# A change to a kernel

A Trainium2 kernel in raw Bass. Each change is traced through the code before it is run; then its result is given, and at the end why.

## The inputs

From the reference program:

~~~python
kernel_name = 'mk_xattn_ffn_d2_seqx_r4_5bd88a'
~~~

The reference program's inputs, by name, type and shape:

~~~text
x: float32 [4, 1024, 256]
ctx_768: float32 [4, 64, 192]
L0_xattn_w_q: float32 [256, 1024]
L0_xattn_w_kv: float32 [192, 2048]
L0_xattn_w_out: float32 [1024, 256]
L0_xattn_b_out: float32 [256]
L0_ffn_w_gate: float32 [768, 256]
L0_ffn_w_up: float32 [768, 256]
L0_ffn_w_down: float32 [256, 768]
L1_xattn_Wq: float32 [256, 1024]
L1_xattn_Wk: float32 [192, 1024]
L1_xattn_Wv: float32 [192, 1024]
L1_xattn_Wo: float32 [1024, 256]
L1_xattn_bo: float32 [256]
L1_xattn_q_down: float32 [256, 32]
L1_xattn_q_up: float32 [32, 1024]
L1_xattn_q_alpha: float32 [1]
L1_xattn_k_down: float32 [192, 32]
L1_xattn_k_up: float32 [32, 1024]
L1_xattn_k_alpha: float32 [1]
L1_xattn_v_down: float32 [192, 32]
L1_xattn_v_up: float32 [32, 1024]
L1_xattn_v_alpha: float32 [1]
L1_xattn_o_down: float32 [1024, 32]
L1_xattn_o_up: float32 [32, 256]
L1_xattn_o_alpha: float32 [1]
L1_xattn_Wk_ipa: float32 [192, 1024]
L1_xattn_Wv_ipa: float32 [192, 1024]
L1_ffn_Wr: float32 [256, 8]
L1_ffn_br: float32 [8]
L1_ffn_W1: float32 [8, 256, 1024]
L1_ffn_b1: float32 [8, 1024]
L1_ffn_W2: float32 [8, 1024, 256]
L1_ffn_b2: float32 [8, 256]
~~~

## The kernel

This version passes the check below. Parts that the changes do not touch are left out, as marked.

~~~python
from contextlib import ExitStack
import concourse.bass as bass
from concourse import mybir
F32 = mybir.dt.float32
I16 = mybir.dt.int16
I32 = mybir.dt.int32
U16 = mybir.dt.uint16
U32 = mybir.dt.uint32
F16 = mybir.dt.float16
ALU = mybir.AluOpType
ACT = mybir.ActivationFunctionType
AX = mybir.AxisListType
RMAX = bass.bass_isa.ReduceOp.max
P = 128
B, S, D = 4, 1024, 256
T = B * S
NT = T // P
DT = D // P
KV, C = 64, 192
C1 = C - P
H, HD = 16, 64
INNER = H * HD
NP = INNER // P
IPA = 4
RANK = 32
FF, QB = 768, 32
FT = FF // P
CH = 512
NC = T // CH
# ... lines 30 to 39 stand in the diff
P_SCALE = 32768.0
MAGIC = 12582912.0
QACT = 32767.0
class Scope:
    taken = []
    def __init__(self, nc, tag):
        self.nc, self.tag, self.ctx = nc, tag, ExitStack()
    def __enter__(self):
        self.ctx.__enter__()
        return self
    def __exit__(self, *a):
        return self.ctx.__exit__(*a)
    def sb(self, name, shape, dt=F32):
        return self.ctx.enter_context(self.nc.sbuf_tensor(f"{self.tag}_{name}", shape, dt))
    def ps(self, name, shape, dt=F32):
        return self.ctx.enter_context(self.nc.psum_tensor(f"{self.tag}_{name}", shape, dt))
    def sem(self, name):
        sem = self.ctx.enter_context(self.nc.semaphore(f"{self.tag}_{name}"))
        self.taken.append(sem)
        return sem
# ... lines 60 to 68 left out
def need(eng, sem, n):
    if not (isinstance(n, int) and n <= 0):
        eng.wait_ge(sem, n)
def in_steps(eng, n, lead, lag, step):
    for k in range(-lead, 4):
        step(k, k % 2)
    with eng.Fori(2, n // 2 - 2, 1) as i:
        for j in range(2):
            step(2 * i + j, j)
    for k in range(n - 4, n + lag):
        step(k, k % 2)
def there(t, n):
    return not isinstance(t, int) or 0 <= t < n
def load(nc, ctx_in, ident, ctxT):
    with Scope(nc, "ld") as s:
        crow = s.sb("crow", [P, 2, C])
        pT = s.ps("pT", [P, 4, P])
        cin = s.sem("cin")
        idz, idr, ctx_t = s.sem("idz"), s.sem("idr"), s.sem("ctx_t")
        block = s.block()
        @block.sync
        def _(sp):
            sp.dma_start(crow[:, :, :], ctx_in.rearrange("(r b) k c -> (b k) r c", r=2)).then_inc(cin, 16)
        @block.gpsimd
        def _(pool):
            nc.gpsimd.memset(ident[:, :], 0.0).then_inc(idz, 1)
            pool.wait_ge(idz, 1)
            nc.gpsimd.affine_select(out=ident[:, :], in_=ident[:, :], compare_op=ALU.not_equal, fill=1.0,
                                    base=0, pattern=[[-1, P]], channel_multiplier=1).then_inc(idr, 1)
        @block.tensor
        def _(pe):
            pe.wait_ge(idr, 1)
            pe.wait_ge(cin, 16)
            for r in range(2):
                nc.tensor.transpose(pT[:, 2 * r, :], crow[:, r, 0:P], ident[:, :])
                last = nc.tensor.transpose(pT[0:C1, 2 * r + 1, :], crow[:, r, P:C], ident[:, :])
            last.then_inc(ctx_t, 1)
        @block.vector
        def _(dve):
            dve.wait_ge(ctx_t, 1)
            for r in range(2):
                nc.vector.tensor_copy(ctxT[:, 0, r * P:(r + 1) * P], pT[:, 2 * r, :])
                nc.vector.tensor_copy(ctxT[0:C1, 1, r * P:(r + 1) * P], pT[0:C1, 2 * r + 1, :])
def prepare_attention(nc, tag, w, ctxT, ident, M, VW, unscale, x=None, x_res=None, stats=None, x_in=()):
    lora = "q_down" in w
    RING = 6
    with Scope(nc, tag) as s:
# ... lines 116 to 120 left out
        if lora:
            wki, wvi = (s.sb(n, [P, 2, INNER]) for n in ("wki", "wvi"))
            down = s.sb("down", [P, 3, 2, RANK])
            odown = s.sb("odown", [P, NP, RANK])
            up = s.sb("up", [RANK, INNER])
# ... lines 126 to 130 left out
        ring = s.ps("ring", [P, RING, CH])
# ... lines 132 to 135 left out
        bound, scale = s.sb("bound", [P, 2]), s.sb("scale", [P, 2])
        block = s.block()
        first, second = [], []
# ... lines 139 to 157 left out
        def _(sp):
            for loads, sem in ((first, early), (second, late)):
                if lora and loads is second:
                    sp.dma_start(up[:, :], w["q_up"]).then_inc(up_in, 16)
                for dst, src in loads:
                    sp.dma_start(dst, src).then_inc(sem, 16)
            for g, sem in enumerate(x_in):
# ... lines 165 to 168 left out
            if lora:
                for n, key in enumerate(("k_up", "v_up")):
                    sp.wait_ge(used, n + 1)
                    sp.dma_start(up[:, :], w[key]).then_inc(up_in, 16)
# ... lines 173 to 179 left out
        def _(pe):
# ... lines 181 to 186 left out
            pe.wait_ge(early, 16 * len(first))
            if lora:
                for i in range(3):
# ... lines 190 to 206 left out
                    pe.sem_inc(used, 1)
# ... lines 208 to 227 left out
            for base, ipa in ((wk, wki if lora else None), (wv, wvi if lora else None)):
                if base is wv:
                    pe.wait_ge(late, 16 * len(second))
                for j in range(NP):
                    b = bank()
                    parts = [(base, 0, KV - IPA), (ipa, KV - IPA, KV)] if lora else [(base, 0, KV)]
# ... lines 234 to 256 left out
        def _(dve):
# ... lines 258 to 262 left out
            dve.wait_ge(early, 16 * len(first))
            if lora:
                nc.vector.tensor_scalar(alpha_r[:, :], alpha[:, :], 1.0 / RANK, None, ALU.mult).then_inc(alpha_s, 1)
                dve.wait_ge(alpha_s, 1)
                for i, wt in enumerate((wq, wk, wv)):
# ... lines 268 to 275 left out
                    for t in range(2):
                        m = rows["qkv"[i]][t]
                        for c in range(2):
                            b = bank()
                            part = wt[0:m, t, c * CH:(c + 1) * CH]
                            nc.vector.scalar_tensor_tensor(out=part, in0=ring[0:m, b, :], scalar=alpha_r[0:m, i:i + 1],
                                                           in1=part, op0=ALU.mult, op1=ALU.add).then_inc(moved, 1)
# ... lines 283 to 285 left out
                for g in range(4):
                    b = bank()
                    part = wo[:, 2 * g:2 * g + 2, :]
                    nc.vector.scalar_tensor_tensor(out=part, in0=ring[:, b, :].rearrange("p (t n) -> p t n", t=2),
                                                   scalar=alpha_r[:, 3:4], in1=part,
                                                   op0=ALU.mult, op1=ALU.add).then_inc(moved, 1)
# ... lines 292 to 314 left out
            def then(ins):
                k[0] += 1
                ins.then_inc(chain, 1)
                dve.wait_ge(chain, k[0])
# ... lines 319 to 327 left out
            dve.sem_inc(sc_r, 1)
            m = 0
            for hi, lo, col in results:
# ... lines 331 to 333 left out
                nc.vector.scalar_tensor_tensor(out=lo, in0=ring[:, b, :].rearrange("p (b n) -> p b n", b=hi.shape[1]),
                                               scalar=scale[:, col:col + 1], in1=hi,
                                               op0=ALU.mult, op1=ALU.subtract).then_inc(moved, 1)
# ... lines 337 to 343 left out
        def _(act):
            act.wait_ge(sc_r, 1)
            for m, (hi, lo, col) in enumerate(results):
                act.wait_ge(made, steps_before + m + 1)
                b = (steps_before + m) % RING
                nc.scalar.activation(hi, ring[:, b, :].rearrange("p (b n) -> p b n", b=hi.shape[1]), ACT.Copy,
                                     scale=scale[:, col:col + 1]).then_inc(hi_r, 1)
def rstd_of(nc, tag, stats, mv, rstd, nmr=None):
    with Scope(nc, tag) as s:
# ... lines 353 to 356 left out
        def _(dve):
# ... lines 358 to 361 left out
            nc.vector.tensor_scalar(ve[:, :], mv[:, :, 1], EPS, None, ALU.add).then_inc(a, 1)
# ... lines 363 to 380 left out
def attention(nc, tag, groups, bias_in, x_res, mv, rstd, nmr, stats, ident, M, VW, unscale, experts_w=None, ssq=None):
# ... lines 382 to 384 left out
    with Scope(nc, tag) as s:
        xn = s.sb("xn", [P, 2, D])
        xnT_hi, xnT_lo = ([s.sb(f"xnT_{n}{j}", [P, DT, P], F16) for j in range(2)] for n in ("hi", "lo"))
# ... lines 388 to 391 left out
        pT_hi, pT_lo = ([s.sb(f"pT_{n}{j}", [P, NP, P], F16) for j in range(2)] for n in ("hi", "lo"))
        bias = s.sb("bias", [P, D])
# ... lines 394 to 396 left out
        ps_y = s.ps("ps_y", [P, CH])
# ... lines 398 to 411 left out
        def _(sp):
            sp.dma_start(bias[:, :], bias_in.unsqueeze(0).to_broadcast([P, D])).then_inc(bias_s, 16)
# ... lines 414 to 428 left out
        def _(pe):
# ... lines 430 to 436 left out
            def scores(t, j):
                pe.wait_ge(xhi_r, t + 1)
                pe.wait_ge(xlo_r, t + 1)
# ... lines 440 to 442 left out
                parts = [(xnT_hi[j], m[0]), (xnT_hi[j], m[1]), (xnT_lo[j], m[0])]
# ... lines 444 to 468 left out
            def step(k, j):
                if there(k + 3, NT):
                    scores(k + 3, (j + 3) % 2)
                if there(k + 4, NT):
                    turn_x(k + 4, j % 2)
                if there(k, NT):
                    turn_probs(k, j)
                if there(k - 1, NT):
                    output(k - 1, (j + 1) % 2)
            in_steps_by(nc.tensor, NT, 4, 1, NS, step)
        @block.scalar
        def _(act):
            def norm(t, j):
                need(act, xT_r, t - 1)
                nc.scalar.activation(xn[:, j, :], tile(x_res, t), ACT.Identity, bias=nmr[:, bass.ds(t, 1)],
                                     scale=rstd[:, bass.ds(t, 1)]).then_inc(xn_r, 1)
            def high_x(t, j):
                act.wait_ge(xT_r, t + 1)
                need(act, sc_r, t - 1)
                nc.scalar.mul(xnT_hi[j][:, :, :], turned(ps_xT), XN_SCALE).then_inc(xhi_r, 1)
# ... lines 489 to 492 left out
            def high_p(t, j):
                need(act, y_r, t - 1)
                for g in range(2):
                    act.wait_ge(pT_r, 2 * t + g + 1)
                    nc.scalar.mul(pT_hi[j][:, 4 * g:4 * g + 4, :], ps_p[:, 4 * g:4 * g + 4, :], P_SCALE).then_inc(phi_r, 1)
            def exps(t, j):
                act.wait_ge(sub_r, t + 1)
                nc.scalar.activation(sc[j][:, :, :], sc[j][:, :, :], ACT.Exp, scale=unscale[:, 0:1]).then_inc(exp_r, 1)
            def squares(t, j):
                act.wait_ge(half_in[j], 16 * (t // 2 + 1))
                act.sem_inc(arrived, 1)
                nc.scalar.activation(half[j][:, :], half[j][:, :], ACT.Square, accum_out=ssq[:, bass.ds(t, 1)]
                                     ).then_inc(ssq_r, 1)
            def step(k, j):
                if there(k + 4, NT):
                    norm(k + 4, j % 2)
                if there(k + 3, NT):
                    take_scores(k + 3, (j + 3) % NS)
                if there(k + 4, NT):
                    high_x(k + 4, j % 2)
                if there(k, NT):
                    high_p(k, j % 2)
                if there(k + 2, NT):
                    exps(k + 2, (j + 2) % NS)
                if experts_w and there(k, NT):
                    squares(k, j % 2)
            in_steps_by(nc.scalar, NT, 4, 0, NS, step)
        @block.vector
        def _(dve):
# ... lines 522 to 526 left out
            def rest_x(t, j):
                dve.wait_ge(xhi_r, t + 1)
                nc.vector.scalar_tensor_tensor(out=xnT_lo[j][:, :, :], in0=turned(ps_xT), scalar=XN_SCALE,
                                               in1=xnT_hi[j][:, :, :], op0=ALU.mult, op1=ALU.subtract).then_inc(xlo_r, 1)
            def rest_p(t, j):
                for g in range(2):
                    dve.wait_ge(phi_r, 2 * t + g + 1)
                    nc.vector.scalar_tensor_tensor(out=pT_lo[j][:, 4 * g:4 * g + 4, :], in0=ps_p[:, 4 * g:4 * g + 4, :],
                                                   scalar=P_SCALE, in1=pT_hi[j][:, 4 * g:4 * g + 4, :],
                                                   op0=ALU.mult, op1=ALU.subtract).then_inc(plo_r, 1)
# ... lines 537 to 544 left out
            def residual(t):
                dve.wait_ge(y_r, t + 1)
                dve.wait_ge(xb_r, t + 1)
                nc.vector.scalar_tensor_tensor(out=tile(x_res, t), in0=ps_y[:, 0:D], scalar=unscale[:, 1:2],
                                               in1=tile(x_res, t), op0=ALU.mult, op1=ALU.add).then_inc(res_r, 1)
# ... lines 550 to 552 left out
            def step(k, j):
                if there(k - 2, NT):
                    residual(k - 2)
                if there(k + 1, NT):
                    sums(k + 1, (j + 1) % NS)
                if there(k - 2, NT):
                    statistics(k - 2)
                if there(k + 1, NT):
                    inverses(k + 1, (j + 1) % NS)
                if there(k + 3, NT):
                    maxima(k + 3, (j + 3) % NS)
                if there(k + 4, NT):
                    rest_x(k + 4, j % 2)
                if there(k, NT):
                    rest_p(k, j % 2)
            in_steps_by(nc.vector, NT, 4, 2, NS, step)
        @block.gpsimd
        def _(pool):
# ... lines 571 to 575 left out
            def subtract(t, j):
# ... lines 577 to 581 left out
            def add_bias(t):
                pool.wait_ge(xn_r, t + 1)
                nc.gpsimd.tensor_tensor(tile(x_res, t), tile(x_res, t), bias[:, :], ALU.add).then_inc(xb_r, 1)
            def step(k, j):
                if there(k + 1, NT):
                    normalise(k + 1, (j + 1) % NS)
                if there(k + 3, NT):
                    subtract(k + 3, (j + 3) % NS)
                if there(k + 4, NT):
                    add_bias(k + 4)
            pool.wait_ge(bias_s, 16)
            in_steps_by(nc.gpsimd, NT, 4, 0, NS, step)
def quantise_weights(nc, w_gate, w_up, w_down, WgT, WuT, WdT, ident):
    NB = FF * D // (P * QB)
    with Scope(nc, "qw") as s:
        w = [s.sb(f"w{i}", [P, NB, QB]) for i in range(3)]
        am, sc, rs = s.sb("am", [P, NB]), s.sb("sc", [P, NB]), s.sb("rs", [P, NB])
        ring = s.ps("ring", [P, 4, CH])
# ... lines 600 to 608 left out
        def _(dve):
            n = [0]
            def then(ins):
                n[0] += 1
                ins.then_inc(c, 1)
                dve.wait_ge(c, n[0])
            for i in range(3):
# ... lines 616 to 623 left out
                nc.vector.tensor_tensor(wi, wi, sc[:, :].unsqueeze(2).to_broadcast(per), ALU.mult).then_inc(ready, 1)
            m = 0
            for i, dst in enumerate((WgT, WuT)):
                for g in range(3):
                    m += 1
                    dve.wait_ge(made, m)
                    nc.vector.tensor_copy(dst[:, :, 2 * g * P:(2 * g + 2) * P],
                                          ring[:, (m - 1) % 4, :].rearrange("p (d n) -> p d n", d=DT)).then_inc(moved, 1)
# ... lines 632 to 653 left out
def quantise_input(nc, x_res, mv, rstd, scale_x, xqT, ident):
    TC = CH // P
    with Scope(nc, "qx") as s:
        xn = [s.sb(f"xn{j}", [P, TC, D]) for j in range(2)]
        am, top, gm, inv = s.sb("am", [P, NC]), s.sb("top", [P, 1]), s.sb("gm", [P, 1]), s.sb("inv", [P, 1])
        ps = [s.ps(f"ps{j}", [P, DT, CH]) for j in range(2)]
        c, xn_r, am_r, top_r, gm_r, t_r, e_r, m_r = (
            s.sem(n) for n in ("c", "xn_r", "am_r", "top_r", "gm_r", "t_r", "e_r", "m_r"))
        block = s.block()
        @block.vector
        def _(dve):
# ... lines 665 to 688 left out
            for n in range(4):
                part = xqT[:, :, n * (T // 4):(n + 1) * (T // 4)]
                nc.vector.tensor_scalar(part, part, inv[:, 0:1], MAGIC, ALU.mult, ALU.add).then_inc(m_r, 1)
# ... lines 692 to 700 left out
        def _(pe):
            def turn(g, j):
# ... lines 703 to 708 left out
                last.then_inc(t_r, 1)
# ... lines 710 to 715 left out
        def _(act):
            with nc.scalar.Fori(0, NC // 2, 1) as i:
                for j in range(2):
                    act.wait_ge(t_r, 2 * i + j + 1)
                    nc.scalar.copy(xqT[:, :, bass.ds((2 * i + j) * CH, CH)], ps[j][:, :, :]).then_inc(e_r, 1)
def gated_mlp(nc, x_res, stats, scale_x, xqT, WgT, WuT, WdT, up_dram, gate):
# ... lines 722 to 724 left out
    with Scope(nc, "gm") as s:
# ... lines 726 to 734 left out
        with Scope(nc, "gu") as z:
# ... lines 736 to 766 left out
            def _(act):
                with nc.scalar.Fori(0, NC, 1) as k:
                    for o in range(FT):
                        act.wait_ge(g_mm, FT * k + o + 1)
                        nc.scalar.activation(gate[:, bass.ds((FT * k + o) * CH, CH)], bank[o][:, :], ACT.Copy,
                                             scale=scale_x[:, 0:1]).then_inc(g_ev, 1)
                def up_half(k, h, first):
# ... lines 774 to 776 left out
                    for i in range(HF):
                        act.wait_ge(u_mm, FT * k + h * HF + i + 1)
                        nc.scalar.activation(stg[h][:, i * CH:(i + 1) * CH], bank[h * HF + i][:, :], ACT.Copy,
                                             scale=scale_x[:, 0:1]).then_inc(u_ev, 1)
                def sigmoid(u, h):
                    act.wait_ge(gq_r, u + 1)
                    nc.scalar.activation(unit(u), gq[h][:, :], ACT.Sigmoid, scale=sc[:, SG:SG + 1]).then_inc(sig_r, 1)
# ... lines 784 to 866 left out
        with Scope(nc, "go") as z:
# ... lines 868 to 882 left out
            def _(act):
                def up_levels(k, h, first):
# ... lines 885 to 888 left out
                    nc.scalar.activation(uf[h], stg[h][:, :], ACT.Copy, scale=sc[:, IU:IU + 1],
                                         bias=MAGIC).then_inc(um_r, 1)
                    act.wait_ge(um_r, u + 1)
                    nc.scalar.activation(uf[h], uf[h], ACT.Copy, bias=-MAGIC).then_inc(uq_r, 1)
# ... lines 893 to 937 left out
        with Scope(nc, "gd") as z:
# ... lines 939 to 948 left out
            def _(act):
                with nc.scalar.Fori(0, NT // 2, 1) as i:
                    for j in range(2):
                        act.wait_ge(ev, 2 * i + j + 1)
                        nc.scalar.copy(tile(x_res, 2 * i + j), new[j]).then_inc(new_c, 1)
            @block.vector
            def _(dve):
                def levels(k, j, first):
                    if not first:
                        dve.wait_ge(mm, TC * (k - 1))
                    nc.vector.tensor_scalar(lv[j], gate[:, bass.ds(k * FT * CH, FT * CH)].rearrange("p (o n) -> p o n", o=FT),
                                            sc[:, IG:IG + 1], MAGIC, ALU.mult, ALU.add).then_inc(o_mg, 1)
                    dve.wait_ge(o_mg, k + 1)
                    nc.vector.tensor_scalar(lv[j], lv[j], MAGIC, None, ALU.subtract).then_inc(o_lv, 1)
                def residual(k, i, first=False):
# ... lines 964 to 967 left out
                    nc.vector.scalar_tensor_tensor(out=new[j], in0=bank[j][:, 0:D], scalar=sc[:, 7:8],
                                                   in1=tile(x_res, t), op0=ALU.mult, op1=ALU.add).then_inc(ev, 1)
# ... lines 970 to 1006 left out
def route(nc, w, b1T, x_res, mv, rstd, ident, w1, w2, ssq, unscale, xs, acc, table):
    TK = 8
# ... lines 1009 to 1011 left out
    with Scope(nc, "rt") as s:
# ... lines 1013 to 1024 left out
        run = s.sb("run", [P, E])
# ... lines 1026 to 1028 left out
        meta = s.sb("meta", [P, TK, 2, 2])
# ... lines 1030 to 1040 left out
        pad = s.sb("pad", [P, ROW])
        ntf, nti, jump = s.sb("ntf", [P, E]), s.sb("nti", [P, E], I32), s.sb("jump", [P, E])
# ... lines 1043 to 1045 left out
        tf = s.sb("tf", [P, 2, NTL])
        cnt = s.sb("cnt", [P, E], I32)
        ps_t = [s.ps(f"ps_t{j}", [P, CH]) for j in range(2)]
        ps_r = [s.ps(f"ps_r{j}", [P, CH]) for j in range(2)]
        ps_c = [s.ps(f"ps_c{j}", [P, CH]) for j in range(2)]
        (r_in, cst, xn_r, t_r, xt_r, sc_mm, sc_r, c, e_r, d_r, b1_t, b1_c, ind_r, rank_mm, cnt_r, padded,
         pay0, pay1, meta_r, acc_in) = (s.sem(n) for n in (
# ... lines 1053 to 1055 left out
        begun, arrived = s.sem("begun"), s.sem("arrived")
# ... lines 1057 to 1061 left out
        def tile(buf, t):
            return buf[:, bass.ds(t, 1), :].rearrange("p a d -> p (a d)")
        def split_half(part, e, m, h):
            return (w1, w2)[m][part][:, bass.ds(e, 1), h * (WN // 2):(h + 1) * (WN // 2)].rearrange("p a n -> p (a n)")
        def walk(eng, tile_step, chunk_step, all_counted=None):
# ... lines 1067 to 1069 left out
            with eng.Fori(1, NK, 1) as c:
# ... lines 1071 to 1078 left out
        def _(sp):
            sp.dma_start(wr[:, :, :], w["L1_ffn_Wr"].rearrange("(t p) e -> p t e", p=P)).then_inc(r_in, 16)
            sp.dma_start(brb[:, :], w["L1_ffn_br"].unsqueeze(0).to_broadcast([P, E])).then_inc(r_in, 16)
            sp.dma_start(b1r[:, :], w["L1_ffn_b1"].rearrange("e (t p) -> (e t) p", p=P)).then_inc(r_in, 16)
            def load_matrix(e, m):
                src = (w["L1_ffn_W1"], w["L1_ffn_W2"])[m]
                rows = src.shape[1] // 2
                for h in range(2):
                    q = 4 * e + 2 * m + h
                    need(sp, wlo_r, q - 3)
                    sp.dma_start(stage[2 * m + h][:, :].rearrange("p (t n) -> p t n", n=src.shape[2]),
                                 src[bass.ds(e, 1), h * rows:(h + 1) * rows, :].rearrange("o (t p) n -> p (o t) n", p=P)
                                 ).then_inc(half_in[2 * m + h], 16)
            for j in range(2):
                load_matrix(0, j)
            with nc.sync.Fori(1, 2, 1) as e:
                for j in range(2):
                    load_matrix(e, j)
            for g in range(B):
                sp.dma_start(acc[g * S:(g + 1) * S, :].rearrange("(p t) d -> p t d", p=P),
                             x_res[:, g * NT // B:(g + 1) * NT // B, :]).then_inc(acc_in, 16)
            with nc.sync.Fori(2, E, 1) as e:
                for j in range(2):
# ... lines 1102 to 1113 stand in the diff
            g = nc.gpsimd
            pool.wait_ge(bm_r, 1)
            g.partition_all_reduce(bmr[:, :, :], bm[:, :, :], P, RMAX).then_inc(bmr_r, 1)
            g.iota(eid[:, :], pattern=[[1, E]], base=0, channel_multiplier=0,
                   allow_small_or_imprecise_dtypes=True).then_inc(cst, 1)
            g.iota(base[:, :], pattern=[[CAP, E]], base=0, channel_multiplier=0,
                   allow_small_or_imprecise_dtypes=True).then_inc(cst, 1)
            g.iota(tid[:, :], pattern=[[1, NTL]], base=0, channel_multiplier=0,
                   allow_small_or_imprecise_dtypes=True).then_inc(cst, 1)
            g.iota(tok[:, :].bitcast(I32), pattern=[[S, B], [1, NT // B]], base=0, channel_multiplier=NT // B).then_inc(cst, 1)
            g.memset(ones[:, :], 1.0).then_inc(cst, 1)
            g.memset(pad[:, 0:ROW - 1], 0.0).then_inc(cst, 1)
            g.iota(pad[:, ROW - 1:ROW].bitcast(I32), pattern=[[0, 1]], base=T, channel_multiplier=1).then_inc(cst, 1)
# ... lines 1127 to 1130 left out
            g.memset(run[:, :], 0.0).then_inc(cst, 1)
            last_row = g.to_reg(E * CAP - 1)
            def send(t, j):
                pool.wait_ge(meta_r, t + 1)
                pool.wait_ge(pay0, t + 1)
                pool.wait_ge(pay1, t + 1)
                pool.sem_inc(begun, 1)
                for k in range(2):
                    g.indirect_dma_start(out=xs[:, :], out_offset=bass.IndirectOffsetOnAxis(ap=row_i[j][:, k:k + 1], axis=0),
                                         in_=pay[j][:, k, :], in_offset=None, bounds_check=last_row,
                                         oob_is_err=True).then_inc(sent[j], 16)
            with g.Fori(0, NT // NB, 1) as i:
# ... lines 1143 to 1147 left out
        def _(pe):
            pe.wait_ge(r_in, 48)
            nc.tensor.transpose(ps_r[0][:, 0:E * HT], b1r[:, :], ident[0:E * HT, 0:E * HT]).then_inc(b1_t, 1)
            pe.wait_ge(b1_c, 1)
            def turn(t, j):
                pe.wait_ge(xn_r, t + 1)
                need(pe, xt_r, t - 1)
                for d in range(DT):
                    last = nc.tensor.transpose(ps_t[j][:, d * P:(d + 1) * P], xn[:, j, d * P:(d + 1) * P], ident[:, :])
                last.then_inc(t_r, 1)
# ... lines 1158 to 1176 left out
        def _(act):
            def copy(t, j):
                act.wait_ge(t_r, t + 1)
                need(act, sc_mm, t - 1)
                nc.scalar.copy(xt[j][:, :, :], ps_t[j][:, 0:D].rearrange("p (d n) -> p d n", d=DT)).then_inc(xt_r, 1)
            def hi(e, m, h):
                act.wait_ge(half_in[2 * m + h], 16 * (e + 1))
                act.sem_inc(arrived, 1)
                nc.scalar.activation(split_half(0, e, m, h), stage[2 * m + h][:, :], ACT.Copy,
                                     scale=wsc[:, m, bass.ds(e, 1)]).then_inc(whi_r, 1)
# ... lines 1187 to 1202 left out
        def _(dve):
# ... lines 1204 to 1211 left out
            def score(t, i):
                dve.wait_ge(sc_mm, t + 1)
                v.tensor_tensor(scores[:, i, :], ps_r[i % 2][:, 0:E], brb[:, :], ALU.add).then_inc(sc_r, 1)
            dve.wait_ge(b1_t, 1)
            v.tensor_copy(b1T[:, :], ps_r[0][:, 0:E * HT]).then_inc(b1_c, 1)
# ... lines 1217 to 1222 left out
            def then(ins):
                n[0] += 1
                ins.then_inc(c, 1)
                dve.wait_ge(c, n[0])
# ... lines 1227 to 1244 left out
            def lo(e, m, h):
                dve.wait_ge(whi_r, 4 * e + 2 * m + h + 1)
                v.scalar_tensor_tensor(out=split_half(1, e, m, h), in0=stage[2 * m + h][:, :],
                                       scalar=wsc[:, m, bass.ds(e, 1)], in1=split_half(0, e, m, h),
                                       op0=ALU.mult, op1=ALU.subtract).then_inc(wlo_r, 1)
            def rows(t, i):
# ... lines 1251 to 1255 left out
                v.tensor_copy(row_i[j][:, :], pos[:, i, :]).then_inc(meta_r, 1)
# ... lines 1257 to 1266 left out
            def chunk_step(c):
# ... lines 1268 to 1271 left out
                def then(ins):
                    k[0] += 1
                    ins.then_inc(link, 1)
                    dve.wait_ge(link, LINKS * c + k[0])
                    dve.sem_inc(linked, 1)
                dve.sem_inc(linked, 1)
# ... lines 1278 to 1280 left out
                v.tensor_tensor(wt[:, 0, :], top[:, :, 1], top[:, :, 0], ALU.subtract).then_inc(d_r, 1)
# ... lines 1282 to 1286 left out
                for n in range(2):
                    last = v.tensor_tensor(oh[:, n, :, :], idf[:, :, n].unsqueeze(2).to_broadcast([P, TK, E]),
                                           eid[:, :].unsqueeze(1).to_broadcast([P, TK, E]), ALU.is_equal)
                then(last)
                v.tensor_tensor(ind[:, :, :], oh[:, 0, :, :], oh[:, 1, :, :], ALU.add).then_inc(ind_r, 1)
                dve.wait_ge(e_r, c + 1)
                dve.sem_inc(linked, 1)
                then(v.tensor_scalar(wt[:, 0, :], wt[:, 1, :], 1.0, None, ALU.add))
                then(v.reciprocal(meta[:, :, 0, 0], wt[:, 0, :]))
                v.tensor_tensor(meta[:, :, 1, 0], wt[:, 1, :], meta[:, :, 0, 0], ALU.mult)
                for n in range(2):
                    v.tensor_copy(meta[:, :, n, 1].bitcast(U32), tok[:, bass.ds(TK * c, TK)])
                dve.wait_ge(rank_mm, 2 * (c + 1))
                dve.sem_inc(linked, 1)
                then(v.tensor_copy(tot[:, :, :], ps_c[1][:, 0:TK * E].rearrange("p (t e) -> p t e", e=E)))
                for e in range(E):
                    last = v.tensor_tensor_scan(incl[:, :, e], ones[:, 0:TK], tot[:, :, e], run[:, e:e + 1],
                                                ALU.mult, ALU.add)
                then(last)
                v.tensor_copy(run[:, :], incl[:, TK - 1, :])
                then(v.tensor_tensor(tot[:, :, :], incl[:, :, :], tot[:, :, :], ALU.subtract))
                then(v.tensor_tensor(tot[:, :, :], ps_c[0][:, 0:TK * E].rearrange("p (t e) -> p t e", e=E), tot[:, :, :],
                                     ALU.add))
                then(v.tensor_tensor(tot[:, :, :], tot[:, :, :], base[:, :].unsqueeze(1).to_broadcast([P, TK, E]), ALU.add))
                for n in range(2):
                    last = v.tensor_tensor(oh[:, n, :, :], oh[:, n, :, :], tot[:, :, :], ALU.mult)
                then(last)
                for n in range(2):
                    last = v.tensor_reduce(posf[:, :, n], oh[:, n, :, :], AX.X, ALU.add)
                then(last)
                then(v.tensor_copy(pos[:, :, :], posf[:, :, :]))
                assert k[0] <= LINKS
                dve.sem_inc(link, LINKS - k[0]) if k[0] < LINKS else None
                if not (isinstance(c, int) and c == 0):
# ... lines 1321 to 1475 stand in the diff
                nc.vector.tensor_copy(hT_hi[j][:, :, :], hT[:, :, :]).then_inc(hhi_r, 1)
                dve.wait_ge(hhi_r, i + 1)
                nc.vector.tensor_tensor(hT_lo[j][:, :, :], hT[:, :, :], hT_hi[j][:, :, :], ALU.subtract).then_inc(hlo_r, 1)
            def weigh(i, j):
                e = look_up(nc.vector, 1, i, E - 1)
# ... lines 1481 to 1523 stand in the diff
        ov = out.rearrange("b s d -> (b s) d")
        block = s.block()
        @block.sync
        def _(sp):
            for g in range(4):
                sp.dma_start(ov[g * T // 4:(g + 1) * T // 4, :], acc[g * T // 4:(g + 1) * T // 4, :]).then_inc(stored, 16)
            sp.wait_ge(stored, 16 * 4)
def program(nc, w, out):
    Scope.taken.clear()
    with Scope(nc, "main") as s:
        x_res = s.sb("x_res", [P, NT, D])
        mv, rstd = s.sb("mv", [P, NT, 2]), s.sb("rstd", [P, NT])
        nmr = s.sb("nmr", [P, NT])
        stats = s.sb("stats", [P, NT, 6])
        ident = s.sb("ident", [P, P])
# ... lines 1539 to 1541 left out
        load(nc, w["ctx_768"], ident, ctxT)
# ... lines 1543 to 1548 left out
        def cross(layer, weights, groups, bias):
            with Scope(nc, f"c{layer}") as z:
                M = [z.sb(f"M{i}", [P, DT, B, INNER], F16) for i in range(2)]
                VW = [z.sb(f"VW{i}", [P, B, NP, D], F16) for i in range(2)]
                unscale = z.sb("unscale", [P, 2])
                if layer == 0:
                    prepare_attention(nc, "pa0", weights, ctxT, ident, M, VW, unscale, w["x"], x_res, stats, x_in)
                else:
                    prepare_attention(nc, "pa1", weights, ctxT, ident, M, VW, unscale)
                rstd_of(nc, f"r{layer}", stats, mv, rstd, nmr)
                attention(nc, f"at{layer}", groups, bias, x_res, mv, rstd, nmr, stats, ident, M, VW, unscale,
# ... lines 1560 to 1562 left out
        with Scope(nc, "f") as z:
            WgT, WuT = z.sb("WgT", [P, DT, FF]), z.sb("WuT", [P, DT, FF])
            WdT = z.sb("WdT", [P, FT, D])
            xqT = z.sb("xqT", [P, DT, T])
            scale_x = z.sb("scale_x", [P, 1])
            quantise_weights(nc, w["L0_ffn_w_gate"], w["L0_ffn_w_up"], w["L0_ffn_w_down"], WgT, WuT, WdT, ident)
            rstd_of(nc, "r2", stats, mv, rstd)
            quantise_input(nc, x_res, mv, rstd, scale_x, xqT, ident)
            gate = z.sb("gate", [P, NC * FT * CH])
            up_dram = nc.dram_tensor("up_scratch", (2 * NC, P, FT // 2 * CH), F32, kind="Internal").ap()
            gated_mlp(nc, x_res, stats, scale_x, xqT, WgT, WuT, WdT, up_dram, gate)
        clear_semaphores(nc, Scope.taken)
        cross(1, l1, [(0, KV - IPA), (KV - IPA, KV)], w["L1_xattn_bo"])
        with Scope(nc, "e") as z:
            w1 = [z.sb(f"w1_{n}", [P, E, WN], F16) for n in ("hi", "lo")]
            w2 = [z.sb(f"w2_{n}", [P, E, WN], F16) for n in ("hi", "lo")]
# ... lines 1579 to 1589 stand in the diff
    import concourse.bacc as bacc
    from concourse.bass_utils import run_bass_kernel_spmd
    nc = bacc.Bacc("TRN2", target_bir_lowering=False, num_devices=1)
    arrays, aps = {}, {}
    for name, a in inputs.items():
        a = np.ascontiguousarray(a)
        arrays[f"in_{name}"] = a
        aps[name] = nc.dram_tensor(f"in_{name}", a.shape, mybir.dt.from_np(a.dtype), kind="ExternalInput").ap()
    out = nc.dram_tensor("out_0", (B, S, D), F32, kind="ExternalOutput").ap()
    program(nc, aps, out)
    r = run_bass_kernel_spmd(nc, [arrays], core_ids=[0])
    return r.results[0]["out_0"]
~~~

## The check

Each version is built for the chip and then run in the instruction-level simulator with its race detector on. The run must end, and the outputs must be finite and agree with the reference within bounds. A version can fail by a data race, a semaphore race, a deadlock, NaN or inf, wrong values, a read of memory that it has not written, or a refusal by the build. The simulator fills memory that was never written with NaN and refuses most reads of bytes that still belong to an earlier tile.

## Change 1, to the kernel above

~~~diff
--- before.py
+++ after.py
@@ -30,10 +30,10 @@
 E, HID = 8, 1024
 HT = HID // P
 WN = D * HID // P
-CAP = T + P
+TR = 2 * P
+CAP = T + TR
 ROW = D + 2
-NTL = (2 * T + E * (P - 1)) // P + 1
-NTL += NTL % 2
+NTL = (2 * T + E * (TR - 1)) // TR
 EPS = 1e-5
 EXPONENT = 0x7F800000
 XN_SCALE = 1024.0
@@ -1102,12 +1102,14 @@
                     load_matrix(e, j)
             sp.wait_ge(cst, CONSTS)
             sp.dma_start(acc[T:T + P, :], pad[:, 0:D]).then_inc(acc_in, 16)
-            sp.dma_start(xs[E * CAP:E * CAP + P, :], pad[:, :]).then_inc(padded, 16)
+            for q in range(TR // P):
+                sp.dma_start(xs[E * CAP + q * P:E * CAP + (q + 1) * P, :], pad[:, :]).then_inc(padded, 16)
             sp.wait_ge(cnt_r, 1)
             for e in range(E):
                 n = nc.sync.value_load(cnt[0:1, e:e + 1], min_val=0, max_val=T)
-                sp.dma_start(xs[bass.ds(n + e * CAP, P), :], pad[:, :]).then_inc(padded, 16)
-            sp.wait_ge(padded, 16 * (E + 1))
+                for q in range(TR // P):
+                    sp.dma_start(xs[bass.ds(n + (e * CAP + q * P), P), :], pad[:, :]).then_inc(padded, 16)
+            sp.wait_ge(padded, 16 * (E + 1) * (TR // P))
             sp.wait_ge(acc_in, 16 * 5)
         @block.gpsimd
         def _(pool):
@@ -1321,155 +1323,146 @@
                     for j in range(NB):
                         dve.wait_ge(sent[j], 32 * TK // NB * c)
             walk(v, tile_step, chunk_step, lambda: v.tensor_copy(cnt[:, :], run[:, :]).then_inc(cnt_r, 1))
-            then(v.tensor_scalar(nti[:, :], run[:, :], float(P - 1), None, ALU.add))
-            then(v.tensor_scalar(nti[:, :], nti[:, :], 7, None, ALU.logical_shift_right))
+            then(v.tensor_scalar(nti[:, :], run[:, :], float(TR - 1), None, ALU.add))
+            then(v.tensor_scalar(nti[:, :], nti[:, :], 8, None, ALU.logical_shift_right))
             then(v.tensor_copy(ntf[:, :], nti[:, :]))
             then(v.tensor_tensor_scan(cum[:, :], ones[:, 0:E], ntf[:, :], 0.0, ALU.mult, ALU.add))
-            v.tensor_scalar(jump[:, :], ntf[:, :], -1.0, float(CAP // P), ALU.mult, ALU.add)
+            v.tensor_scalar(jump[:, :], ntf[:, :], -1.0, float(CAP // TR), ALU.mult, ALU.add)
             then(v.tensor_tensor(ge[:, :, :], tid[:, :].unsqueeze(2).to_broadcast([P, NTL, E]),
                                  cum[:, :].unsqueeze(1).to_broadcast([P, NTL, E]), ALU.is_ge))
             then(v.tensor_reduce(tf[:, 1, :], ge[:, :, :], AX.X, ALU.add))
             then(v.tensor_tensor(ge[:, :, :], ge[:, :, :], jump[:, :].unsqueeze(1).to_broadcast([P, NTL, E]), ALU.mult))
             then(v.tensor_reduce(tf[:, 0, :], ge[:, :, :], AX.X, ALU.add))
             then(v.tensor_tensor(tf[:, 0, :], tf[:, 0, :], tid[:, :], ALU.add))
-            v.tensor_scalar(table[:, 0, :], tf[:, 0, :], float(E * CAP // P), None, ALU.min)
+            v.tensor_scalar(table[:, 0, :], tf[:, 0, :], float(E * CAP // TR), None, ALU.min)
             v.tensor_scalar(table[:, 1, :], tf[:, 1, :], float(E - 1), None, ALU.min)
-def experts(nc, b2, b1T, w1, w2, unscale, ident, xs, acc, table):
+def experts(nc, b2, b1T, x_res, w1, w2, unscale, ident, xs, acc, table):
+    Q = TR // P
     with Scope(nc, "ex") as s:
-        row = [s.sb(f"row{j}", [P, ROW]) for j in range(2)]
-        meta = [s.sb(f"meta{j}", [P, 2]) for j in range(2)]
-        mt = [s.sb(f"mt{j}", [P, 2]) for j in range(2)]
-        xT = s.sb("xT", [P, DT, P])
-        xT_hi, xT_lo = ([s.sb(f"xT_{n}{j}", [P, DT, P], F16) for j in range(2)] for n in ("hi", "lo"))
-        h = [s.sb(f"h{j}", [P, HID]) for j in range(2)]
-        hT = s.sb("hT", [P, HT, P])
-        hT_hi, hT_lo = ([s.sb(f"hT_{n}{j}", [P, HT, P], F16) for j in range(2)] for n in ("hi", "lo"))
-        yb = [s.sb(f"yb{j}", [P, D]) for j in range(2)]
-        yo = [s.sb(f"yo{j}", [P, D]) for j in range(2)]
-        b2s = s.sb("b2s", [P, E, D])
-        ps_t = s.ps("ps_t", [P, CH])
-        ps_h = [s.ps(f"ps_h{j}", [P, HID]) for j in range(2)]
-        ps_u = s.ps("ps_u", [P, HT, P])
-        ps_y = s.ps("ps_y", [P, CH])
-        b2_in, t_r, xf_r, xhi_r, xlo_r, h_mm, h_r, u_r, hf_r, hhi_r, hlo_r, y_mm, meta_r, mt_r, yb_r, yo_r, added = (
-            s.sem(n) for n in ("b2_in", "t_r", "xf_r", "xhi_r", "xlo_r", "h_mm", "h_r", "u_r", "hf_r", "hhi_r", "hlo_r",
+        row = [s.sb(f"row{j}", [P, Q, ROW]) for j in range(2)]
+        meta = [s.sb(f"meta{j}", [P, Q, 2]) for j in range(2)]
+        mt = [s.sb(f"mt{j}", [P, Q, 2]) for j in range(2)]
+        xT_hi, xT_lo = ([s.sb(f"xT_{n}{j}", [P, DT, TR], F16) for j in range(2)] for n in ("hi", "lo"))
+        hT = s.sb("hT", [P, HT, TR])
+        hT_hi, hT_lo = ([s.sb(f"hT_{n}{j}", [P, HT, TR], F16) for j in range(2)] for n in ("hi", "lo"))
+        yb = s.sb("yb", [P, Q, D])
+        yo = [s.sb(f"yo{j}", [P, Q, D]) for j in range(2)]
+        b2s = x_res[:, 0:E, :]
+        ps_t = s.ps("ps_t", [P, DT, TR])
+        ps_h = s.ps("ps_h", [P, HT, TR])
+        ps_y = [s.ps(f"ps_y{j}", [P, Q, D]) for j in range(2)]
+        b2_in, t_r, xhi_r, xlo_r, h_mm, hf_r, hhi_r, hlo_r, y_mm, meta_r, mt_r, yb_r, yo_r, added = (
+            s.sem(n) for n in ("b2_in", "t_r", "xhi_r", "xlo_r", "h_mm", "hf_r", "hhi_r", "hlo_r",
                                "y_mm", "meta_r", "mt_r", "yb_r", "yo_r", "added"))
         row_in = [s.sem(f"row_in{j}") for j in range(2)]
         begun, turned = s.sem("begun"), s.sem("turned")
         block = s.block()
         def look_up(eng, what, i, top):
             return eng.value_load(table[0:1, what, bass.ds(i, 1)], min_val=0, max_val=top)
-        def flat(ps):
-            return ps[:, 0:D].rearrange("p (d n) -> p d n", d=DT)
+        def in_pairs(eng, lead, lag, step):
+            odd = NTL % 2
+            for k in range(-lead, 4 + odd):
+                step(k, k % 2)
+            with eng.Fori(2, NTL // 2 - 2, 1) as i:
+                for j in range(2):
+                    step(2 * i + (j + odd), (j + odd) % 2)
+            for k in range(NTL - 4, NTL + lag):
+                step(k, k % 2)
         @block.sync
         def _(sp):
-            def load(i, j, first):
-                r = look_up(nc.sync, 0, i, E * CAP // P)
-                if not first:
-                    sp.wait_ge(t_r, i - 1)
-                    sp.wait_ge(meta_r, i - 1)
-                sp.dma_start(row[j][:, :], xs[bass.ds(r * P, P), :]).then_inc(row_in[j], 16)
-            load(0, 0, True)
-            load(1, 1, True)
-            sp.dma_start(b2s[:, :, :], b2.unsqueeze(0).to_broadcast([P, E, D])).then_inc(b2_in, 16)
-            with nc.sync.Fori(1, NTL // 2, 1) as m:
-                for j in range(2):
-                    load(2 * m + j, j, False)
+            def load(i, j):
+                r = look_up(nc.sync, 0, i, E * CAP // TR)
+                need(sp, t_r, i - 1)
+                need(sp, meta_r, i - 1)
+                sp.dma_start(row[j][:, :, :], xs[bass.ds(r * TR, TR), :].rearrange("(q p) d -> p q d", p=P)
+                             ).then_inc(row_in[j], 16)
+            def step(k, j):
+                if there(k + 3, NTL):
+                    load(k + 3, (j + 1) % 2)
+            load(0, 0)
+            sp.dma_start(b2s, b2.unsqueeze(0).to_broadcast([P, E, D])).then_inc(b2_in, 16)
+            in_pairs(nc.sync, 2, 0, step)
         @block.tensor
         def _(pe):
             def turn_x(i, j):
                 pe.wait_ge(row_in[j], 16 * (i // 2 + 1))
-                need(pe, xf_r, i)
-                need(pe, xhi_r, i)
+                need(pe, xlo_r, i)
                 for d in range(DT):
-                    last = nc.tensor.transpose(ps_t[:, d * P:(d + 1) * P], row[j][:, d * P:(d + 1) * P], ident[:, :])
+                    for q in range(Q):
+                        last = nc.tensor.transpose(ps_t[:, d, q * P:(q + 1) * P], row[j][:, q, d * P:(d + 1) * P], ident[:, :])
                 last.then_inc(t_r, 1)
             def up(i, j):
                 e = look_up(nc.tensor, 1, i, E - 1)
-                need(pe, xhi_r, i + 1)
-                need(pe, xlo_r, i + 1)
-                need(pe, h_r, i - 1)
+                pe.wait_ge(xhi_r, i + 1)
+                pe.wait_ge(xlo_r, i + 1)
                 whi, wlo = (x[:, :, :].rearrange("p e n -> p (e n)") for x in w1)
-                parts = [(xT_hi[j], whi), (xT_hi[j], wlo), (xT_lo[j], whi)]
-                for c in range(2):
-                    for n, (d, (a, b)) in enumerate((d, p) for d in range(DT) for p in parts):
-                        last = nc.tensor.matmul(ps_h[j][:, c * CH:(c + 1) * CH], a[:, d, :],
-                                                b[:, bass.ds(e * WN + d * HID + c * CH, CH)],
-                                                start=(n == 0), stop=(n == 3 * DT - 1))
-                last.then_inc(h_mm, 1)
-            def turn_h(i, j):
-                need(pe, h_r, i + 1)
                 for g in range(2):
                     need(pe, hf_r, 2 * (i - 1) + g + 1)
                     for n in range(4 * g, 4 * g + 4):
-                        last = nc.tensor.transpose(ps_u[:, n, :], h[j][:, n * P:(n + 1) * P], ident[:, :])
-                    last.then_inc(u_r, 1)
+                        m = 0
+                        for d in range(DT):
+                            for a, b in ((whi, xT_hi[j]), (whi, xT_lo[j]), (wlo, xT_hi[j])):
+                                last = nc.tensor.matmul(ps_h[:, n, :], a[:, bass.ds(e * WN + d * HID + n * P, P)], b[:, d, :],
+                                                        start=(m == 0), stop=(m == 3 * DT - 1))
+                                m += 1
+                    last.then_inc(h_mm, 1)
             def down(i, j):
                 e = look_up(nc.tensor, 1, i, E - 1)
-                need(pe, hhi_r, i + 1)
-                need(pe, hlo_r, i + 1)
-                need(pe, yb_r, i)
+                pe.wait_ge(hhi_r, i + 1)
+                pe.wait_ge(hlo_r, i + 1)
+                need(pe, yb_r, i - 1)
                 whi, wlo = (x[:, :, :].rearrange("p e n -> p (e n)") for x in w2)
-                for n in range(HT):
-                    for m, (a, b) in enumerate(((hT_hi[j], whi), (hT_hi[j], wlo), (hT_lo[j], whi))):
-                        last = nc.tensor.matmul(ps_y[:, 0:D], a[:, n, :], b[:, bass.ds(e * WN + n * D, D)],
-                                                start=(n == 0 and m == 0), stop=(n == HT - 1 and m == 2))
+                for q in range(Q):
+                    for n in range(HT):
+                        for m, (a, b) in enumerate(((hT_hi[j], whi), (hT_hi[j], wlo), (hT_lo[j], whi))):
+                            last = nc.tensor.matmul(ps_y[j][:, q, :], a[:, n, q * P:(q + 1) * P],
+                                                    b[:, bass.ds(e * WN + n * D, D)],
+                                                    start=(n == 0 and m == 0), stop=(n == HT - 1 and m == 2))
                 last.then_inc(y_mm, 1)
             def step(k, j):
                 if there(k + 1, NTL):
-                    up(k + 1, 1 - j)
+                    up(k + 1, (j + 1) % 2)
                 if there(k + 2, NTL):
                     turn_x(k + 2, j)
                 if there(k, NTL):
-                    turn_h(k, j)
-                if there(k - 1, NTL):
-                    down(k - 1, 1 - j)
-            in_steps(nc.tensor, NTL, 2, 1, step)
+                    down(k, j)
+            in_pairs(nc.tensor, 2, 0, step)
         @block.scalar
         def _(act):
-            def split_x(i, j):
+            def high_x(i, j):
                 act.wait_ge(t_r, i + 1)
-                need(act, xlo_r, i)
-                nc.scalar.mul(xT[:, :, :], flat(ps_t), XN_SCALE).then_inc(xf_r, 1)
-                need(act, h_mm, i - 1)
-                nc.scalar.mul(xT_hi[j][:, :, :], flat(ps_t), XN_SCALE).then_inc(xhi_r, 1)
+                need(act, h_mm, 2 * (i - 1))
+                nc.scalar.mul(xT_hi[j][:, :, :], ps_t[:, :, :], XN_SCALE).then_inc(xhi_r, 1)
             def relu(i, j):
                 e = look_up(nc.scalar, 1, i, E - 1)
-                need(act, hlo_r, i)
                 for g in range(2):
-                    act.wait_ge(u_r, 2 * i + g + 1)
+                    act.wait_ge(h_mm, 2 * i + g + 1)
+                    need(act, hlo_r, i)
                     act.sem_inc(turned, 1)
                     for n in range(4 * g, 4 * g + 4):
-                        last = nc.scalar.activation(hT[:, n, :], ps_u[:, n, :], ACT.Relu,
-                                                    bias=b1T[:, bass.ds(e * HT + n, 1)])
+                        last = nc.scalar.activation(hT[:, n, :], ps_h[:, n, :], ACT.Relu,
+                                                    bias=b1T[:, bass.ds(e * HT + n, 1)], scale=unscale[:, 0, bass.ds(e, 1)])
                     last.then_inc(hf_r, 1)
             def step(k, j):
+                if there(k + 1, NTL):
+                    relu(k + 1, (j + 1) % 2)
                 if there(k + 2, NTL):
-                    split_x(k + 2, j)
-                if there(k, NTL):
-                    relu(k, j)
-            in_steps(nc.scalar, NTL, 2, 0, step)
+                    high_x(k + 2, j)
+            in_pairs(nc.scalar, 2, 0, step)
         @block.vector
         def _(dve):
-            def take_h(i, j):
-                e = look_up(nc.vector, 1, i, E - 1)
-                dve.wait_ge(h_mm, i + 1)
-                need(dve, u_r, 2 * (i - 1))
-                nc.vector.tensor_scalar(h[j][:, :], ps_h[j][:, :], unscale[:, 0, bass.ds(e, 1)], None,
-                                        ALU.mult).then_inc(h_r, 1)
             def take_meta(i, j):
                 dve.wait_ge(row_in[j], 16 * (i // 2 + 1))
                 need(dve, mt_r, i - 1)
-                nc.vector.tensor_copy(meta[j][:, :], row[j][:, D:ROW]).then_inc(meta_r, 1)
+                nc.vector.tensor_copy(meta[j][:, :, :], row[j][:, :, D:ROW]).then_inc(meta_r, 1)
             def keep_meta(i, j):
-                need(dve, added, 16 * (i - 1))
+                need(dve, added, 16 * Q * (i - 1))
                 dve.wait_ge(meta_r, i + 1)
-                nc.vector.tensor_copy(mt[j][:, :], meta[j][:, :]).then_inc(mt_r, 1)
+                nc.vector.tensor_copy(mt[j][:, :, :], meta[j][:, :, :]).then_inc(mt_r, 1)
             def rest_x(i, j):
-                dve.wait_ge(xf_r, i + 1)
                 dve.wait_ge(xhi_r, i + 1)
-                need(dve, h_mm, i - 1)
-                nc.vector.tensor_tensor(xT_lo[j][:, :, :], xT[:, :, :], xT_hi[j][:, :, :], ALU.subtract).then_inc(xlo_r, 1)
+                nc.vector.scalar_tensor_tensor(out=xT_lo[j][:, :, :], in0=ps_t[:, :, :], scalar=XN_SCALE,
+                                               in1=xT_hi[j][:, :, :], op0=ALU.mult, op1=ALU.subtract).then_inc(xlo_r, 1)
             def split_h(i, j):
                 dve.wait_ge(hf_r, 2 * i + 2)
                 need(dve, y_mm, i - 1)
@@ -1481,43 +1474,39 @@
                 if isinstance(i, int) and i == 0:
                     dve.wait_ge(b2_in, 16)
                 dve.wait_ge(y_mm, i + 1)
-                nc.vector.scalar_tensor_tensor(out=yb[j][:, :], in0=ps_y[:, 0:D], scalar=unscale[:, 1, bass.ds(e, 1)],
-                                               in1=b2s[:, bass.ds(e, 1), :].rearrange("p a d -> p (a d)"),
+                need(dve, yo_r, i)
+                nc.vector.scalar_tensor_tensor(out=yb[:, :, :], in0=ps_y[j][:, :, :], scalar=unscale[:, 1, bass.ds(e, 1)],
+                                               in1=b2s[:, bass.ds(e, 1), :].to_broadcast([P, Q, D]),
                                                op0=ALU.mult, op1=ALU.add).then_inc(yb_r, 1)
                 dve.wait_ge(yb_r, i + 1)
                 dve.wait_ge(mt_r, i + 1)
-                nc.vector.tensor_scalar(yo[j][:, :], yb[j][:, :], mt[j][:, 0:1], None, ALU.mult).then_inc(yo_r, 1)
+                nc.vector.tensor_tensor(yo[j][:, :, :], yb[:, :, :], mt[j][:, :, 0:1].to_broadcast([P, Q, D]),
+                                        ALU.mult).then_inc(yo_r, 1)
             def step(k, j):
-                if there(k - 2, NTL):
-                    weigh(k - 2, j)
                 if there(k - 1, NTL):
-                    keep_meta(k - 1, 1 - j)
+                    weigh(k - 1, (j + 1) % 2)
+                if there(k, NTL):
+                    keep_meta(k, j)
                 if there(k + 1, NTL):
-                    take_h(k + 1, 1 - j)
-                    take_meta(k + 1, 1 - j)
+                    take_meta(k + 1, (j + 1) % 2)
+                    split_h(k + 1, (j + 1) % 2)
                 if there(k + 2, NTL):
                     rest_x(k + 2, j)
-                if there(k, NTL):
-                    split_h(k, j)
-            in_steps(nc.vector, NTL, 2, 2, step)
+            in_pairs(nc.vector, 2, 1, step)
         @block.gpsimd
         def _(pool):
             last_row = nc.gpsimd.to_reg(T + P - 1)
-            def add(i, j, first):
+            def add(i, j):
                 pool.wait_ge(yo_r, i + 1)
-                if not first:
-                    pool.wait_ge(added, 16 * i)
-                pool.sem_inc(begun, 1)
-                nc.gpsimd.indirect_dma_start(out=acc[:, :],
-                                             out_offset=bass.IndirectOffsetOnAxis(ap=mt[j][:, 1:2].bitcast(U32), axis=0),
-                                             in_=yo[j][:, :], in_offset=None, bounds_check=last_row, oob_is_err=True,
-                                             compute_op=ALU.add).then_inc(added, 16)
-            add(0, 0, True)
-            add(1, 1, False)
-            with nc.gpsimd.Fori(1, NTL // 2, 1) as m:
-                for j in range(2):
-                    add(2 * m + j, j, False)
-            pool.wait_ge(added, 16 * NTL)
+                for q in range(Q):
+                    need(pool, added, 16 * (Q * i + q))
+                    pool.sem_inc(begun, 1)
+                    nc.gpsimd.indirect_dma_start(out=acc[:, :],
+                                                 out_offset=bass.IndirectOffsetOnAxis(ap=mt[j][:, q, 1:2].bitcast(U32), axis=0),
+                                                 in_=yo[j][:, q, :], in_offset=None, bounds_check=last_row, oob_is_err=True,
+                                                 compute_op=ALU.add).then_inc(added, 16)
+            in_pairs(nc.gpsimd, 0, 0, add)
+            pool.wait_ge(added, 16 * Q * NTL)
 def store_acc(nc, acc, out):
     with Scope(nc, "sa") as s:
         stored = s.sem("stored")
@@ -1579,11 +1568,11 @@
             b1T = z.sb("b1T", [P, E * HT])
             unscale = z.sb("unscale", [P, 2, E])
             table = z.sb("table", [P, 2, NTL], I32)
-            xs = nc.dram_tensor("xs", (E * CAP + P, ROW), F32, kind="Internal").ap()
+            xs = nc.dram_tensor("xs", (E * CAP + TR, ROW), F32, kind="Internal").ap()
             acc = nc.dram_tensor("acc", (T + P, D), F32, kind="Internal").ap()
             rstd_of(nc, "r4", stats, mv, rstd)
             route(nc, w, b1T, x_res, mv, rstd, ident, w1, w2, ssq, unscale, xs, acc, table)
-            experts(nc, w["L1_ffn_b2"], b1T, w1, w2, unscale, ident, xs, acc, table)
+            experts(nc, w["L1_ffn_b2"], b1T, x_res, w1, w2, unscale, ident, xs, acc, table)
             store_acc(nc, acc, out)
 def kernel(**inputs):
     import numpy as np
~~~

### Trace

1. The diff in order.
 - Constants: `TR = 256`, `CAP = 4352`, `NTL = (8192 + 8*255)//256 = 10232//256 = 39`. The rounding to even is gone.
 - Route, SP: two pad DMAs for each place in `xs`; the wait on `padded` becomes 16*9*2 = 288.
 - Route, DVE: `+255`, shift by 8, `CAP // TR = 17`, clamp at 136.
 - Experts, buffers: `row`, `meta`, `mt`, `yo` gain a Q = 2 dimension, `yb` becomes single, `b2s` becomes a view of `x_res`, and `xT`, `h`, `ps_u` go. `ps_t`, `ps_h` and two `ps_y` take PSUM.
 - Experts, loops: `in_pairs` serves all five engines. `up` now produces the hidden layer already transposed; `turn_h` and `take_h` go; `relu` takes a scale.
 - Pool: two accumulating scatters per tile. `xs` grows to `E*CAP + TR` rows, and `x_res` is passed in.

2. Is 39 enough tiles? The sum of ceil(n_e/256) is at most floor((8192 + 8*255)/256) = 39. The table's row tile is `tid` plus the sum of (17 - nt_e) over finished experts. An unused tile has all eight finished: 136 - total + tid >= 136, clamped to 136. Rows 136*256 = 34816 to 35071 are exactly the extra rows of `xs`, so nothing leaves the tensor.

3. Is every row of a read tile written? Pads cover n..n+255 after each expert's rows, and a tile ends by n+255 at the latest. With n = 4096, e = 7, q = 1 the write ends at 30464+4096+256 = 34816, inside. Experts' regions do not overlap, and neither do the two q pieces. The pad index is `T + p`, repeated for q = 1. Does one scatter then see a duplicate? A scatter takes 128 rows, and at most 128 consecutive pad rows have distinct indices modulo 128, so none repeats. The largest index is T+127 = `last_row`. `padded` is incremented 2 + 16 = 18 times by 16, which is 288 and matches.

4. `in_pairs` with NTL = 39: odd = 1, prologue k = -2..4; the loop i = 2..16 gives k = 2i+1, 2i+2, so 5..34; epilogue 35..38 (to 39 with lag 1). No index is skipped or repeated. Parity passed is (j+1)%2, equal to k%2. In the loop k+3 is at most 37 and k-1 at least 4, so the always-true `there` is harmless. SP loads 0, then k = -2 loads 1 into slot 1, and k = 35 loads 38.

5. Row slots. `load(i)` waits `t_r >= i-1` and `meta_r >= i-1`, so both readers of tile i-2 have finished. Load 2 waits for 1 and 1. `row_in[j]` receives its next 16 only after both PE and DVE passed the previous wait, so no two DMAs share it in flight.

6. PSUM: `ps_t` 2*256*4 = 2 KiB, `ps_h` 8 KiB, `ps_y` 2*2 KiB: 7 banks. In `ps_h`, g = 0 is banks 0 and 1 of it, g = 1 banks 2 and 3. Could PE write a bank that ACT reads? `need(pe, hf_r, 2 * (i - 1) + g + 1)` waits for the same half of tile i-1. At i = 5 these are 9 and 10. Two groups share each bank, but one finishes before the next starts; the Trainium skill's PSUM page says a first matmul clears bits and not data, so the finished half keeps its values. The same holds for q in `ps_y`.

7. `ps_t`: ACT reads after `t_r`, DVE waits `xhi_r >= i+1`, and PE's next turn waits `xlo_r >= i`. The three accesses are a chain. `ps_y[j]` is rewritten after `yb_r >= i-1`, which is tile i-2's read.

8. SBUF reuse with the removed waits. `xT_hi[j]`: `h_mm >= 2*(i-1)` is both halves of `up(i-2)`. `rest_x` lost its own `h_mm` wait; does anything protect `xT_lo[j]`? It waits `xhi_r >= i+1`, incremented by an ACT instruction after that `h_mm` wait, so the order is carried. `hT`: `relu(i)` waits `hlo_r >= i`. `hT_hi[j]`: `y_mm >= i-1`. `yb`: `need(dve, yo_r, i)`.

9. `mt[j]` and `yo[j]`: `keep_meta(i)` waits `added >= 32*(i-1)`, both scatters of every tile through i-2. At i = 2 that is 32. `weigh(i)` comes one step later on the same engine, so `yo[j]` is free too. Pool waits 16*(2i+q) before each scatter, leaving one accumulation in flight; the DMA page of the Trainium skill requires waiting for an earlier accumulate on the same bytes. Final 16*78 = 1248 fits 78 scatters.

10. Deadlock? Step k on PE: `up(k+1)` needs `rest_x(k+1)` (DVE step k-1) and `relu(k)` (ACT step k-1); `turn_x(k+2)` needs the same `rest_x`; `down(k)` needs `split_h(k)` (DVE step k-1). ACT step k: `relu(k+1)` needs `up(k+1)` and `split_h(k)`. DVE step k: `weigh(k-1)` needs PE step k-1; `split_h(k+1)` needs ACT's relu of this step; `rest_x(k+2)` needs `high_x`, later in ACT's step and fed by `turn_x(k+2)`, which precedes `down(k)`. First trip k = -2: `turn_x(0)`, `high_x(0)`, `rest_x(0)`. No cycle appears, and the last trip only drops terms.

11. Arithmetic. `up` loads W[:, 128 hidden columns] as stationary and `xT` [d, 256 tokens] as moving, giving [hidden, tokens]. The largest column is 7*2048+1024+896+128 = 16384, the row's end. Products are hi·hi, hi·lo, lo·hi, six per group, and `stop` is at m = 5. The scale now runs over hidden partitions; is it equal on all? The computation of `unscale` is in left-out lines; its visible source is `partition_all_reduce`, and a per-partition weight scale could not have been undone after contraction before. Bias `e*HT + n` fits transposed output, and relu(scale*x + b) is the earlier value.

12. `b2s` overwrites `x_res[:, 0:8, :]`. Its last readers are in route: the copies to `acc` are awaited by `acc_in >= 80` (4 + 1 DMAs), and engine reads end with route's block. `store_acc` reads only `acc`. DVE waits `b2_in` before the first `weigh`.

13. Space. Experts before: 2064+32+1024+2048+8192+4096+8192+2048+2048+8192 = 37936 bytes. After: 4128+64+4096+8192+16384+2048+4096 = 39008. `table` falls from 576 to 312, so net growth is 808. Residents `x_res`, `w1`, `w2` are 163840; visible small buffers bring the total near 207500 against about 212992. Some resident lines are left out, but the margin is several times the growth. Operands: each DVE instruction has one PSUM input, and Pool touches none. The stationary operand now has a register offset; the Trainium skill does not forbid this, and its alignment stays at element size.

14. No fault was met. The riskiest new access is the shared `ps_h`, written by PE half by half while ACT reads; `need(pe, hf_r, 2 * (i - 1) + g + 1)` closes it. The remaining doubt is in the builder's registers for the many offsets on PE and in unseen residents. The forecast is a pass.

Verdict before the run: it passes the check (chance of passing: 84 in 100).

### Result

The version passed the check. It also gave the right result on a Trainium2 chip.

## Why change 1 passed

A near version failed with a data race:

~~~text
RaceCondition: Single-core race (core 0)
READ(acc) without proper synchronization with prior op WRITE(acc) that updates ex_added to 240, but this READ only waited on ex_added >= 224 since its last clear or decrement (32 increments before that are not counted). Both are SDMA packets (numbered per (queue, engine) ring, over the whole run, in the order their producers registered them): prior is packet #78 on SWDGE queue 0 (qPoolDynamic) engine 0; current is packet #79 on SWDGE queue 0 (qPoolDynamic) engine 0: same ring (engine 0), but no packet from #78 up to (not including) #79 carries DMB, and a bit on the later packet itself orders n [cut]
[cut]
~~~

From that version to this one:

~~~diff
--- before.py
+++ after.py
@@ -1499,7 +1499,7 @@
             def add(i, j):
                 pool.wait_ge(yo_r, i + 1)
-                need(pool, added, 16 * Q * i)
-                pool.sem_inc(begun, 1)
                 for q in range(Q):
+                    need(pool, added, 16 * (Q * i + q))
+                    pool.sem_inc(begun, 1)
                     nc.gpsimd.indirect_dma_start(out=acc[:, :],
                                                  out_offset=bass.IndirectOffsetOnAxis(ap=mt[j][:, q, 1:2].bitcast(U32), axis=0),
~~~

The easiest place to break is the accumulation into `acc`, since each tile now issues two scatters with `compute_op=ALU.add`. `need(pool, added, 16 * (Q * i + q))` keeps every scatter behind the full completion of the one before it.

The near version waited once per tile, on `16 * Q * i`. Its message fits tile 7. The q = 0 scatter takes `ex_added` to 240, the fifteenth increment of 16. The q = 1 scatter, whose accumulate reads `acc`, had only waited for 32 * 7 = 224. The new wait for i = 7, q = 1 is 16 * 15 = 240. The kernel before the change had one scatter per tile, behind `pool.wait_ge(added, 16 * i)`.

The rule is in the message and on the Trainium skill's DMA page: a shared ring does not order a later DMA's read or write after an earlier DMA's write, an accumulate reads its destination and writes it later, and here only the completion semaphore puts it after the earlier scatter's write. By the code, the two halves of a tile can share only pad rows of `acc`, which `store_acc` never copies out. Damage to the output from the near version is therefore doubtful, and its chip behaviour is not run.

The other new sharing is also ordered: `ps_h` by `hf_r`, `ps_t` by `xlo_r`, `ps_y[j]` by `yb_r`, and `mt[j]` by `added` at `16 * Q * (i - 1)`.

The trace in hindsight. The forecast was right. Step 9 holds the decisive check: it counts 16*(2i+q) before each scatter, the very wait that the near version lacked for q = 1, and 1248 at the end. Step 14 ranks `ps_h` as riskiest instead, and its line does close it.

Step 13 is false in "each DVE instruction has one PSUM input". The true count is at most one: `take_meta`, `keep_meta`, `split_h` and the final multiply into `yo` have none.

Step 10 leaves SP and Pool out of its cycle search. Step 11's equal scale across partitions and step 13's total rest on left-out lines. The pass settles the build's space and register doubts, and the simulator and chip results both support the scale.

To carry over. When a change splits one accumulating indirect DMA per tile into several that can touch the same bytes, check that each one waits for the full completion count of the one before it, inside the tile as well as between tiles.
